# A change to a kernel

A Trainium2 kernel in Tile for eight cores. Each change is traced through the code before it is run; then its result is given, and at the end why.

## The inputs

From the reference program:

~~~python
kernel_name = 'mk_adaln_d1_jaxref_r8_2fb08e'
~~~

The reference program's inputs, by name, type and shape, before any split over the cores:

~~~text
L0_attn_x: bfloat16 [8, 1024, 128]
L0_attn_enc_q: bfloat16 [8, 128, 16]
L0_attn_enc_v: bfloat16 [8, 128, 16]
L0_attn_metric_w1: bfloat16 [128, 64]
L0_attn_metric_b1: bfloat16 [64]
L0_attn_metric_w2: bfloat16 [64, 128]
L0_attn_metric_b2: bfloat16 [128]
L0_attn_base_metric: bfloat16 [8, 16]
L0_attn_hebb_U: bfloat16 [8, 16, 4]
L0_attn_hebb_V: bfloat16 [8, 4, 16]
L0_attn_decoder: bfloat16 [128, 128]
L0_ffn_Wr: bfloat16 [8, 128]
L0_ffn_A: bfloat16 [8, 64, 128]
L0_ffn_Bw: bfloat16 [8, 128, 64]
L0_c: bfloat16 [8, 128]
L0_wmod: bfloat16 [128, 768]
~~~

## The kernel

This version passes the check below. Parts that the changes do not touch are left out, as marked.

~~~python
from contextlib import ExitStack
import numpy as np
import concourse.bass as bass
from concourse import mybir
D = mybir.dt
A = mybir.AluOpType
F = mybir.ActivationFunctionType
X = mybir.AxisListType.X
NH, HD, T, DM = 8, 16, 1024, 128
BIG = 60000.0
SC = 0.25
CHUNKS = ((0, 1, 2), (3,))
def input_shard_spec():
    s = ("core_a", "core_b", "hbm")
    return {"L0_attn_x": (s, None, None), "L0_c": (s, None)}
def _tables():
    p = np.arange(128)
    cols, parts = {}, []
    off = 0
    def add(name, arr):
        nonlocal off
        arr = np.asarray(arr, dtype=np.float64)
        cols[name] = (off, arr.shape[1])
        parts.append(arr)
        off += arr.shape[1]
# ... lines 26 to 29 left out
    add("mask", np.tile(np.concatenate([prev, np.zeros((128, 32)), cur], 1), (1, 4)))
# ... lines 31 to 56 left out
def _layers():
    for p in (1, 2, 4, 8, 16):
        k = p
        while k >= 1:
            yield p, k
            k //= 2
def kernel(tc, ins, outs):
    nc = tc.nc
    V, S, G, P = nc.vector, nc.scalar, nc.gpsimd, nc.tensor
    f16, f32, bf = D.float16, D.float32, D.bfloat16
    out = outs[0]
    big, cols, sm = _tables()
    NB = big.shape[1]
# ... lines 70 to 73 left out
    LNEXP = "natural_log_exp_and_others"
    with ExitStack() as es:
        sb = es.enter_context(tc.sbuf_pool(name="sb", bufs=1))
        pp = ExitStack()
        ps = pp.enter_context(tc.tile_pool(name="ps", bufs=8, space=bass.MemoryType.PSUM, reuse_waits="tile"))
        def bank(dt=f32, name="bk"):
            return ps.tile([128, 512 if dt == f32 else 1024], dt, name=name, tag="bk")
        def tl(shape, dt, name, **kw):
            return sb.tile(shape, dt, name=name, **kw)
# ... lines 83 to 128 left out
        def cst(name):
            o, n = cols[name]
            return cb[:, o:o + n]
        ident = ident_t[:]
        FT = tl([128, 8, 2, 4, 32], f16, "FT")
# ... lines 134 to 146 left out
        ET = mybir.EngineType
# ... lines 148 to 155 left out
        mcol = tl([128, 6], f32, "mcol")
        m1 = tl([128, 2], f32, "m1")
        ca1, cb1 = m1[:, 0:1], m1[:, 1:2]
        sa16 = tl([128, 1], f16, "sa16")
        wq1 = tl([128, 128], f16, "wq1")
        wqc = tl([128, 128], f16, "wqc")
        qrow = tl([128, 128], f16, "qrow")
        st = tl([128, 8, 6], f32, "st")
        mv = tl([128, 8, 2], f32, "mv")
        lv = tl([128, 8], f32, "lv")
        rstd = tl([128, 8], f32, "rstd")
        xT = tl([128, 8, 128], bf, "xT")
        xn = tl([128, 8, 128], f16, "xn")
        hT = tl([128, 64 + T], f16, "hT")
        qt = tl([128, 8, 128], f16, "qt")
        qtm = tl([128, 4, 128], f16, "qtm")
        xc = tl([128, 8, 128], f16, "xc")
        modp = bank(name="modp")
        def bs(k):
            V.bn_stats(st[:, k, :], x8[:, k, :])
        def ba(k):
            V.bn_aggr(mv[:, k, :], st[:, k, :])
        def mkxn(E_, k):
            E_.tensor_scalar(xn[:, k, :], x8[:, k, :], mv[:, k, 0:1], rstd[:, k:k + 1], A.subtract, A.mult)
        G.tensor_copy(wvec[:, 0:1], cs[:, 3:4])
        warm = bank(name="warm")
        sbk = {}
        with tc.manual_schedule(engines={ET.DVE, ET.PE, ET.Activation, ET.Pool}):
            S.activation(ec[:], ccol[:], F.Exp, scale=-1.0)
            def vpz(g):
                G.memset(vp[:, g:g + 8].rearrange("p b h e -> p (b h e)").bitcast(f32), 0.0)
# ... lines 187 to 194 left out
            def xtr(hf):
                xp_ = bank(name="xp_")
                for k in range(4 * hf, 4 * hf + 4):
                    P.matmul(xp_[:, 128 * (k % 4):128 * (k % 4) + 128], lhsT=x8[:, k, :], rhs=ident, start=True, stop=True)
                return xp_
            def xte(hf, xp_):
                S.activation(xT[:, 4 * hf:4 * hf + 4, :], xp_[:].rearrange("p (k n) -> p k n", k=4), F.Copy)
            def rsd(a, b):
                S.activation(lv[:, a:b], mv[:, a:b, 1], F.Ln, bias=cs[:, 1:2])
                S.activation(rstd[:, a:b], lv[:, a:b], F.Exp, scale=-0.5)
            xp0 = xtr(0)
            xte(0, xp0)
            V.tensor_tensor(scol[:], ec[:], ccol[:], A.mult)
            for j in range(2):
                P.matmul(modp[:, j:j + 1], lhsT=wmod[:, 128 * j:128 * j + 128], rhs=scol[:], start=True, stop=True)
            bs(2)
            bs(3)
            ba(2)
            ba(3)
            bs(4)
            V.tensor_scalar(m1[:, 0:1], modp[:, 1:2], 1.0, None, A.add)
            V.tensor_copy(sa16[:], modp[:, 0:1])
            V.tensor_copy(mcol[:, 0:2], modp[:, 0:2])
            bs(5)
            V.tensor_scalar(wq1[:], wqf, ca1, None, A.mult)
            ba(4)
            ba(5)
            rsd(0, 4)
            wqp = bank(name="wqp")
            P.matmul(wqp[:, 128:256], lhsT=sa16[:].to_broadcast([128, 128]), rhs=wqf, start=True, stop=True)
            P.matmul(wqp[:, 0:128], lhsT=cen[:], rhs=wq1[:], start=True, stop=True)
            S.activation(wqc[:], wqp[:, 0:128], F.Copy)
            S.activation(qrow[:], wqp[:, 128:256], F.Copy)
            xp1 = xtr(1)
            xte(1, xp1)
            bs(6)
            bs(7)
            ba(6)
            ba(7)
            rsd(4, 8)
            G.tensor_copy(b1f[:], b1[:])
            G.tensor_scalar(b2s[:], bmr[:].rearrange("o h e -> o (h e)"), 10.0, None, A.mult)
            G.tensor_tensor(b2s[:], b2s[:], b2r[:], A.add)
            G.tensor_copy(bb[:, 0, :], b2s[:])
            bbi = G.tensor_tensor(bb[:, 1, :], b2s[:], bb[:, 0, :], A.subtract)
            mkxn(G, 5)
            pts = []
            for j in range(2):
                pts.append(bank(name="pt"))
                for k in range(4):
                    P.matmul(pts[j][:, 128 * k:128 * k + 128], lhsT=xT[:, 4 * j + k, :], rhs=wqc[:], start=True, stop=True)
            for k in range(5):
                V.scalar_tensor_tensor(qt[:, k, :], pts[k // 4][:, 128 * (k % 4):128 * (k % 4) + 128], rstd[:, k:k + 1], qrow[:], A.mult, A.add)
            for k in range(5, 8):
                S.activation(qtm[:, k - 4, :], pts[1][:, 128 * (k - 4):128 * (k - 4) + 128], F.Copy, scale=rstd[:, k:k + 1])
            S.preload_act_table_set("gelu_and_others")
            V.tensor_scalar(qt[:, 0:5, :], qt[:, 0:5, :], 0.0, None, A.max)
            V.tensor_tensor(qt[:, 5:8, :], qtm[:, 1:4], qrow[:].unsqueeze(1).to_broadcast([128, 3, 128]), A.add)
            V.tensor_scalar(qt[:, 5:8, :], qt[:, 5:8, :], 0.0, None, A.max)
            zp = bank(name="zp")
            for k in range(8):
                P.matmul(zp[:, 0:1], lhsT=qt[:, k, :], rhs=wvec[:], start=(k == 0), stop=(k == 7))
            sig = tl([128, 1], f16, "sig")
            V.tensor_copy(sig[:], zp[:, 0:1])
            P.matmul(zp[0:64, 1:2], lhsT=w1[:], rhs=sig[:], start=True, stop=True)
            gel = tl([64, 1], f16, "gel")
            S.activation(gel[:], zp[0:64, 1:2], F.Gelu, bias=b1f[:])
            S.preload_act_table_set(LNEXP)
            mp = bank(name="mp")
            for j in range(2):
                P.matmul(mp[:, 0:128], lhsT=ones1[:], rhs=bb[:, j, :], start=(j == 0), stop=False)
            P.matmul(mp[:, 0:128], lhsT=gel[:].to_broadcast([64, 128]), rhs=w2[:], start=False, stop=True)
            for j in range(2, 6):
                P.matmul(modp[:, j:j + 1], lhsT=wmod[:, 128 * j:128 * j + 128], rhs=scol[:], start=True, stop=True)
            for k in range(5):
                mkxn(V, k)
            V.tensor_copy(mcol[:, 2:6], modp[:, 2:6])
            V.tensor_scalar(m1[:, 1:2], mcol[:, 4:5], 1.0, None, A.add)
            ua = tl([128, 128], f32, "ua")
            mps = tl([128, 128], f32, "mps")
            u0 = tl([128, 128], f32, "u0")
            V.tensor_copy(mps[:], mp[:, 0:128])
            V.scalar_tensor_tensor(ua[:], mps[:], -1.0, mps[:], A.mult, A.min)
            V.tensor_scalar(u0[:], mps[:], 0.1, 0.0, A.mult, A.max)
            S.activation(ua[:], ua[:], F.Exp, scale=0.1)
            S.activation(ua[:], ua[:], F.Ln, bias=1.0)
            V.tensor_tensor(ua[:], ua[:], u0[:], A.add)
            S.activation(ua[:], ua[:], F.Ln, scale=SC * SC)
            srow = tl([128, 128], f16, "srow")
            srow_ins = S.activation(srow[:], ua[:], F.Exp, scale=0.5)
            for k in (6, 7):
                mkxn(G, k)
            ub = tl([128, 8, 4], f16, "ub")
            G.tensor_tensor(ub[:], hu[:].unsqueeze(1).to_broadcast([128, 8, 4]), cst("m32").rearrange("p (h k) -> p h k", h=8), A.mult)
            g2 = mcol[:, 2:6:3]
            gsg = tl([128, 2], f32, "gsg")
            gab = tl([128, 2], f32, "gab")
            gcol = tl([128, 2], f16, "gcol")
            G.tensor_scalar(gsg[:], g2, -1.0, None, A.mult)
            G.tensor_scalar(gab[:, 1:2], g2[:, 1:2], gsg[:, 1:2], None, A.max)
            G.tensor_scalar(gab[:, 0:1], g2[:, 0:1], gsg[:, 0:1], None, A.max)
            G.tensor_scalar(gab[:], gab[:], 0.25, None, A.max)
            G.tensor_scalar(gsg[:], g2, 0.0, 2.0, A.is_ge, A.mult)
            G.tensor_scalar(gsg[:], gsg[:], -1.0, None, A.add)
            G.tensor_tensor(gcol[:], gsg[:], gab[:], A.mult)
            cps = tl([128, 130], f16, "cps")
            G.tensor_scalar(cps[:, 0:128], cst("cent"), cb1, None, A.mult)
            G.tensor_copy(cps[:, 128:129], mcol[:, 3:4])
            for g in range(8, 32, 8):
                vpz(g)
            for k in range(8):
                G.tensor_scalar(xc[:, k, :], x8[:, k, :], mv[:, k, 0:1], None, A.subtract)
            for hq in range(4):
                sbk[0, hq] = bank(name="sp_")
                P.matmul(sbk[0, hq][:, 0:384], lhsT=ident, rhs=cst("mask"), start=True, stop=False, skip_group_check=True)
            for _ in range(8):
                P.matmul(warm[:], lhsT=ident, rhs=qt[:, 0:4, :].rearrange("p k n -> p (k n)"), start=True, stop=True)
        qc = tl([128, T], f16, "qc")
        gt = tl([128, T], f16, "gt")
# ... lines 314 to 318 left out
        def fmul(a, n):
            bs = slice(a, a + n)
            fq = FT[:, bs].rearrange("p b t q e -> p b (t q) e")
            V.tensor_tensor(fq[:, :, :, 0:16], qt[:, bs, :].rearrange("p b (h e) -> p b h e", e=16), srow[:].rearrange("p (h e) -> p h e", e=16).unsqueeze(1).to_broadcast([128, n, 8, 16]), A.mult)
            S.activation(sq[:, bs], fq[:, :, :, 0:16], F.Square)
        def fred(a, n):
            bs = slice(a, a + n)
            V.tensor_reduce(nn[:, bs], sq[:, bs], X, A.add)
        def fhl(j):
            js = slice(4 * j, 4 * j + 4)
            fq = FT[:, js].rearrange("p b t q e -> p b (t q) e")
            nb_ = nn[:, js].unsqueeze(3).to_broadcast([128, 4, 8, 2])
            V.tensor_copy(fq[:, :, :, 16:20:2], nb_)
            V.tensor_tensor(fq[:, :, :, 17:20:2], nb_, fq[:, :, :, 16:20:2], A.subtract)
        def ftr(u):
            fps[u] = [bank(f16, name="fp") for _ in range(2 if u == 0 else 1)]
            for f_ in fps[u]:
                for b in range(2):
                    for t in range(2):
                        P.transpose(f_[:, 256 * t + 128 * b:256 * t + 128 * b + 128], FT[:, 2 * u + b, t].rearrange("p q e -> p (q e)"), ident)
        def fev(u, kind):
            fv = fps[u][-1 if kind else 0][:, 0:512].rearrange("p (t n) -> p t n", t=2)
            o = 256 * u
            dst = lt[:, :, o:o + 256] if kind else ft[:, :, 64 + o:320 + o]
            sc_, bi_ = cs[:, 4 + 2 * kind:5 + 2 * kind], cs[:, 5 + 2 * kind:6 + 2 * kind]
            if u == 3 or (u == 0 and kind):
                S.activation(dst, fv, F.Identity, bias=bi_, scale=sc_)
            else:
                V.tensor_scalar(dst, fv, sc_, bi_, A.mult, A.add)
        R = [16 * len(c) for c in CHUNKS]
        K = [tl([128, 96, R[c]], f16, f"K{c}") for c in range(2)]
        EE = [tl([128, 96, R[c]], f16, f"EE{c}") for c in range(2)]
        nbuf = [[tl([128, 64, R[c]], f16, f"n{c}{i}") for i in range(2)] for c in range(2)]
        def layer(c, li, rs, src, dst, defer=False):
            ops = []
            def tt(o, a, b, op):
                ops.append(lambda: V.tensor_tensor(o, a, b, op))
            def cp(o, a):
                ops.append(lambda: V.tensor_copy(o, a))
            emit_layer(c, li, rs, src, dst, tt, cp)
            if not defer:
                for f in ops:
                    f()
            return ops
        def emit_layer(c, li, rs, src, dst, tt, cp):
# ... lines 364 to 375 left out
            def fl(ap):
                if len(ap.shape) == 5:
                    return ap.rearrange("p b m k r -> p b m (k r)") if rs == slice(0, R[c]) else ap
                return ap.rearrange("p b k r -> p b (k r)") if rs == slice(0, R[c]) else ap
            for a_, b_, x_, y_ in prs:
                tt(fl(x_), fl(a_), fl(b_), A.min)
                tt(fl(y_), fl(a_), fl(b_), A.max)
            if k != p:
                assert rs == slice(0, R[c])
                n = 2 * p // k
                se = src[:, 0:64, :].rearrange("p (b n k) r -> p b n (k r)", n=n, k=k)
                de = dst[:, 0:64, :].rearrange("p (b n k) r -> p b n (k r)", n=n, k=k)
                cp(de[:, :, 0::n - 1], se[:, :, 0::n - 1])
        LAY = list(_layers())
        def kmin(c, rs):
            V.tensor_tensor(K[c][:, 0:32, rs], K[c][:, 0:32, rs], K[c][:, 64:96, rs], A.min)
        def scores(c, ul):
            u = CHUNKS[c][ul]
            bks = [sbk[u, hq] if (u, hq) in sbk else bank(name="sp_") for hq in range(4)]
            for hq in range(4):
                if (u, hq) in sbk:
                    continue
                P.matmul(bks[hq][:, 0:384], lhsT=ident, rhs=cst("mask"), start=True, stop=False, skip_group_check=True)
            for t in range(2):
                for bpl in range(2):
                    for s in range(4):
                        for hq in range(4):
                            pr = slice(32 * hq, 32 * hq + 32)
                            g = 8 * u + 4 * bpl + s
                            o = 96 * (2 * t + bpl)
                            P.matmul(bks[hq][32 * s:32 * s + 32, o:o + 96], lhsT=lt[pr, t, 32 * g:32 * g + 32], rhs=ft[pr, t, 32 * g:32 * g + 96], start=False, stop=True, skip_group_check=True)
            return bks
        def sevac(c, ul, bks, hqs, E_):
            rs = slice(16 * ul, 16 * ul + 16)
            kv = K[c][:, :, rs].rearrange("p c (b t q) -> p q t b c", t=2, q=4)
            for hq in hqs:
                src = bks[hq][:, 0:384].rearrange("p (t b c) -> p t b c", t=2, b=2)
                if E_ is S:
                    last = S.activation(kv[:, hq], src, F.Relu)
                else:
                    last = V.tensor_scalar(kv[:, hq], src, 0.0, None, A.max)
            return last
        def first(ul):
            rs = slice(16 * ul, 16 * ul + 16)
            kmin(0, rs)
            layer(0, 0, rs, K[0], nbuf[0][0])
        with tc.issue_after(srow_ins.ins), tc.manual_schedule(engines={ET.DVE, ET.PE, ET.Activation}):
# ... lines 423 to 437 left out
            fev(1, 1)
            ftr(2)
            sevac(0, 0, b0, range(4), S)
            b1_ = scores(0, 1)
            ftr(3)
            fev(2, 0)
            fev(2, 1)
            sevac(0, 1, b1_, range(4), S)
            first(0)
            b2_ = scores(0, 2)
            sevac(0, 2, b2_, range(4), S)
            first(1)
            fev(3, 0)
            fev(3, 1)
            layer(0, 1, slice(0, 32), nbuf[0][0], nbuf[0][1])
            first(2)
            layer(0, 1, slice(32, 48), nbuf[0][0], nbuf[0][1])
            b3_ = scores(1, 0)
            last = sevac(1, 0, b3_, range(4), S)
        def expop(c, ul):
            rs = slice(16 * ul, 16 * ul + 16)
            d = tl([128, 64, 16], f32, "dd", tag="dd", bufs=2)
            yield S.activation(d[:], K[c][:, 0:64, rs], F.Ln, bias=cs[:, 0:1], scale=1.0 / (SC * SC))
            yield S.activation(d[:], d[:], F.Exp, scale=0.5)
            S.activation(EE[c][:, 0:64, rs], d[:], F.Exp, scale=-1.0)
            G.tensor_tensor(EE[c][:, 64:96, rs], EE[c][:, 0:32, rs], cst("mc").unsqueeze(2).to_broadcast([128, 32, 16]), A.mult)
            yield G.tensor_tensor(EE[c][:, 0:32, rs], EE[c][:, 0:32, rs], EE[c][:, 64:96, rs], A.subtract)
        st_ = {}
        qsc = tl([128, 8, 8, 16], f16, "qsc")
        def pieces1():
            for hf in range(2):
                tp = bank(f16, name="tp")
                for k in range(4):
                    P.transpose(tp[:, 128 * k:128 * k + 128], xn[:, 4 * hf + k, :], ident)
                S.activation(hT[:, 64 + 512 * hf:64 + 512 * hf + 512], tp[:, 0:512], F.Identity, bias=mcol[:, 0:1], scale=ca1)
                if hf == 0:
                    G.tensor_copy(hT[:, 0:64], hT[:, 64:65].to_broadcast([128, 64]))
                yield
            for hf in range(2):
                tp = bank(f16, name="tp")
                for k in range(4):
                    P.transpose(tp[:, 128 * k:128 * k + 128], qt[:, 4 * hf + k, :], ident)
                S.activation(qc[:, 512 * hf:512 * hf + 512], tp[:, 0:512], F.Copy)
                yield
            for gq in range(8):
                pv = bank(name="pv")
                for b in range(4):
                    g = 4 * gq + b
                    P.matmul(pv[0:96, 128 * b:128 * b + 128], lhsT=hT[:, 32 * g:32 * g + 96], rhs=wvf, start=True, stop=True)
                vv = vp[0:96, 4 * gq:4 * gq + 4].rearrange("p b (a two) (x e) -> p (b a) (two x) e", two=2, x=2)[:, :, 0:4:3, :]
                S.activation(vv, pv[0:96, :].rearrange("p (ba two e) -> p ba two e", two=2, e=16), F.Relu)
                yield
            pb = bank(name="pb")
            fbv = fb[:].rearrange("h (j e) r -> h j (e r)", j=4)
            for j in range(4):
                P.matmul(pb[:, 128 * j:128 * j + 128], lhsT=fbv[:, j, :], rhs=ident, start=True, stop=True)
            S.activation(bt[:], pb[:].rearrange("p (j d) -> p j d", j=4), F.Copy)
            yield
            pa = bank(name="pa")
            for j in range(4):
                P.matmul(pa[:, 128 * j:128 * j + 128], lhsT=fa[:, j, :], rhs=ident, start=True, stop=True)
            S.activation(at[:], pa[:].rearrange("p (j d) -> p j d", j=4), F.Copy)
            yield
            for j in range(4):
                pj = bank(name="pj")
                P.matmul(pj[:, 0:129], lhsT=at[:, j, :], rhs=cps[:, 0:129], start=True, stop=True)
                S.activation(ap_[:, j, 0:129], pj[:, 0:129], F.Copy)
            yield
            for ul in (1, 2, 0):
                yield from expop(0, ul)
            qs = tl([128, T], f16, "qs")
            nqt = bank(name="nqt")
            for j in range(2):
                S.activation(qs[:, 512 * j:512 * j + 512], qc[:, 512 * j:512 * j + 512], F.Square, scale=1.0 / 16)
                for b in range(4 * j, 4 * j + 4):
                    P.matmul(nqt[:, 8 * b:8 * b + 8], lhsT=qs[:, 128 * b:128 * b + 128], rhs=cst("h8"), start=True, stop=True)
                yield
            nqs = tl([128, 64], f32, "nqs")
            S.activation(nqs[:], nqt[:, 0:64], F.Copy)
            rqe = tl([128, 64], f32, "rqe")
            S.activation(rqe[:], nqt[:, 0:64], F.Ln, bias=cs[:, 2:3], scale=256.0)
            S.activation(rqe[:], rqe[:], F.Exp, scale=-0.5)
            G.tensor_scalar(nqs[:], nqs[:], 0.04 / 256, 0.1, A.is_gt, A.mult)
            rqt = tl([128, 8, 8], f16, "rqt")
            G.tensor_tensor(rqt[:].rearrange("p b h -> p (b h)"), rqe[:], nqs[:], A.mult)
            for j in range(2):
                js = slice(4 * j, 4 * j + 4)
                G.tensor_tensor(qsc[:, js], qt[:, js, :].rearrange("p b (h e) -> p b h e", e=16), rqt[:, js].unsqueeze(3).to_broadcast([128, 4, 8, 16]), A.mult)
            yield
        def gtpiece():
            qsT = tl([128, T], f16, "qsT")
            for hf in range(2):
                tp = bank2("xx", f16)
                for k in range(4):
                    P.transpose(tp[:, 128 * k:128 * k + 128], qsc[:, 4 * hf + k].rearrange("p h e -> p (h e)"), ident)
                S.activation(qsT[:, 512 * hf:512 * hf + 512], tp[:, 0:512], F.Copy)
            for j in range(2):
                sl = slice(512 * j, 512 * j + 512)
                hh = bank2("yp")
                P.matmul(hh[:], lhsT=hm[:].rearrange("p h e -> p (h e)"), rhs=qsT[:, sl], start=True, stop=True)
                S.activation(gt[:, sl], hh[:], F.Copy)
        def pieces2():
            yield from expop(1, 0)
        at = tl([128, 4, 128], f16, "at")
        bt = tl([128, 4, 128], f16, "bt")
        ap_ = tl([128, 4, 130], f16, "ap_")
        ut = tl([32, 128], f16, "ut")
        hm0 = tl([128, 16], f32, "hm0")
        hm = tl([128, 8, 16], f16, "hm")
        wrt = tl([128, 8], f16, "wrt")
        wrp = tl([128, 8], f16, "wrp")
        sbwr = tl([1, 8], f32, "sbwr")
        grow = tl([128, 256], f32, "grow")
        ga_r, gb_r = grow[:, 0:128], grow[:, 128:256]
        decg = tl([128, 128], f16, "decg")
        dsum = tl([128, 1], f32, "dsum")
        djk = tl([128, 128], f32, "djk")
        decp = tl([128, 128], f16, "decp")
        q0 = tl([128, 4], f16, "q0")
        n0 = tl([128, 4], f32, "n0")
        o0 = tl([128, 1], f16, "o0")
# ... lines 559 to 562 left out
        pq1 = pieces1()
        def fill(n=1, it=None):
            for _ in range(n):
                next(it or pq1, None)
        def gates1():
            fill(1)
            up = bank(f16, name="up")
            P.transpose(up[0:32, 0:128], ub[:].rearrange("p h k -> p (h k)"), ident)
            S.activation(ut[:], up[0:32, 0:128], F.Copy)
            wrt_p = bank(name="wrt_p")
            P.matmul(wrt_p[:, 0:8], lhsT=wr[:], rhs=ident[0:8, 0:8], start=True, stop=True)
            S.activation(wrt[:], wrt_p[:, 0:8], F.Copy)
            mrow = bank(name="mrow")
            for j in range(2):
                P.matmul(mrow[:, 128 * j:128 * j + 128], lhsT=gcol[:, j:j + 1].to_broadcast([128, 128]), rhs=ident, start=True, stop=True)
            S.activation(grow[:], mrow[:, 0:256], F.Copy)
            G.tensor_tensor(decg[:], dec[:], ga_r, A.mult)
            hp_ = bank(name="hp_")
            P.matmul(hp_[:, 0:16], lhsT=ut[:], rhs=hv[:], start=True, stop=True)
            S.activation(hm0[:], hp_[:, 0:16], F.Copy)
            G.tensor_tensor(hm[:], hm0[:].unsqueeze(1).to_broadcast([128, 8, 16]), cst("hblk").rearrange("p (h e) -> p h e", h=8), A.mult)
            wps = bank(name="wps")
            P.matmul(wps[:, 0:8], lhsT=cps[:, 0:128], rhs=wrt[:], start=True, stop=True)
            P.matmul(wps[0:1, 8:16], lhsT=cps[:, 128:129], rhs=wrt[:], start=True, stop=True)
            S.activation(wrp[:], wps[:, 0:8], F.Copy)
            S.activation(sbwr[:], wps[0:1, 8:16], F.Copy)
            fill(1)
            v0p = bank(name="v0p")
            P.matmul(v0p[:, 0:1], lhsT=wvf, rhs=hT[:, 64:65], start=True, stop=True)
            P.matmul(v0p[:, 1:2], lhsT=wqf, rhs=hT[:, 64:65], start=True, stop=True)
# ... lines 593 to 599 left out
            S.activation(n0[:, 0:2], v0p[:, 2:4], F.Copy)
            S.activation(n0[:, 2:3], n0[:, 2:3], F.Exp, scale=-0.5)
            G.tensor_scalar(n0[:, 0:1], n0[:, 0:1], 0.04 / 256, 0.1, A.is_gt, A.mult)
            G.tensor_tensor(n0[:, 0:1], n0[:, 0:1], n0[:, 1:2], A.mult)
            G.tensor_tensor(n0[:, 0:1], n0[:, 0:1], n0[:, 2:3], A.mult)
            G.tensor_tensor(n0[:, 0:1], n0[:, 0:1], q0[:, 0:1], A.add)
            G.tensor_tensor(o0[:], n0[:, 0:1], q0[:, 1:2], A.mult)
            fill(3)
            P.matmul(v0p[:, 4:5], lhsT=decp[:], rhs=o0[:], start=True, stop=False)
            P.matmul(v0p[:, 4:5], lhsT=xc[:, 0, :], rhs=ident[:, 0:1], start=False, stop=True)
            S.activation(x0s[:], v0p[:, 4:5], F.Square)
            S.activation(x0[:], v0p[:, 4:5], F.Copy)
            fill(1)
            lg = bank(name="lg")
            P.matmul(lg[0:1, 8:9], lhsT=x0s[:], rhs=onesb[:], start=True, stop=True)
            P.matmul(lg[0:1, 0:8], lhsT=x0[:], rhs=wrp[:], start=True, stop=True)
# ... lines 616 to 621 left out
        def gates():
            m8 = tl([1, 8], f32, "m8")
            V.max(m8[:], l1[:])
            msk = tl([1, 8], f32, "msk")
            G.tensor_scalar(msk[:], l1[:], m8[:, 1:2], None, A.is_ge)
            ls = tl([1, 8], f32, "ls")
            G.tensor_scalar(ls[:], l1[:], m8[:, 0:1], None, A.subtract)
            S.activation(ls[:], ls[:], F.Exp)
            fill(1)
            ex = tl([1, 8], f32, "ex")
            G.tensor_tensor(ex[:], ls[:], msk[:], A.mult)
            sm1 = tl([1, 1], f32, "sm1")
            ej = tl([1, 8], f32, "ej")
            S.activation(ej[:], ex[:], F.Copy, accum_out=sm1[:])
            fill(1)
            S.activation(sm1[:], sm1[:], F.Ln)
            S.activation(sm1[:], sm1[:], F.Exp, scale=-1.0)
            gv = tl([1, 8], f16, "gv")
            S.activation(gv[:], ex[:], F.Copy, scale=sm1[:])
            fill(1)
            gp = bank(name="gp")
            for j in range(2):
                P.matmul(gp[:, 0:4], lhsT=hsel[:, j, :], rhs=gv[:, j:8:2], start=(j == 0), stop=(j == 1))
            gc = tl([128, 4], f32, "gc")
            S.activation(gc[:], gp[:, 0:4], F.Copy)
            btg = tl([128, 4, 128], f16, "btg")
            for j in range(4):
                S.activation(btg[:, j, :], bt[:, j, :], F.Copy, scale=gc[:, j:j + 1])
            fill(1)
            m2p = bank(name="m2p")
            for j in range(4):
                P.matmul(m2p[:, 0:128], lhsT=ap_[:, j, 0:128], rhs=btg[:, j, :], start=(j == 0), stop=False)
            P.matmul(m2p[:, 0:128], lhsT=cps[:, 0:128], rhs=ident, start=False, stop=True)
            k2p = bank(name="k2p")
            for j in range(4):
                P.matmul(k2p[0:1, 0:128], lhsT=ap_[:, j, 128:129], rhs=btg[:, j, :], start=(j == 0), stop=False)
            P.matmul(k2p[0:1, 0:128], lhsT=cps[:, 128:129], rhs=ident, start=False, stop=True)
            k2 = tl([1, 128], f16, "k2")
            m2f = tl([128, 128], f32, "m2f")
            S.activation(m2f[:], m2p[:, 0:128], F.Copy)
            G.tensor_tensor(m2c[:], m2f[:], gb_r, A.mult)
            S.activation(k2[:], k2p[0:1, 0:128], F.Copy)
            P.matmul(k2p[:, 128:256], lhsT=ones1[:], rhs=k2[:], start=True, stop=True)
            k2b = tl([128, 128], f32, "k2b")
            fill(1)
            S.activation(k2b[:], k2p[:, 128:256], F.Copy)
            G.tensor_tensor(k2b[:], k2b[:], gb_r, A.mult)
            st_["k2b"] = k2b
        m2c = tl([128, 128], f16, "m2c")
        xk = tl([128, 8, 128], f16, "xk")
        oT = tl([128, T], f16, "oT")
        ob = tl([128, 4, 2, 128], bf, "ob")
        W = [tl([128, R[c] // 4, 96, 4], f16, f"W{c}") for c in range(2)]
        thr = [tl([128, R[c]], f16, f"thr{c}") for c in range(2)]
        def net(c):
# ... lines 677 to 679 left out
            for li, (p, k) in enumerate(LAY):
                dst = nbuf[c][bi]
                bi ^= 1
                if not (li < 2 and c == 0):
                    ops += layer(c, li, slice(0, Rr), cur, dst, True)
                cur = dst
            f0 = nbuf[c][bi]
            ops.append(lambda: V.tensor_tensor(f0[:, 0:32, :], cur[:, 0:32, :], cur[:, 32:64, :][:, ::-1, :], A.min))
            ops.append(lambda: V.tensor_tensor(f0[:, 32:48, :], f0[:, 0:16, :], f0[:, 16:32, :], A.max))
            ops.append(lambda: V.tensor_tensor(f0[:, 48:56, :], f0[:, 32:40, :], f0[:, 40:48, :], A.max))
            ops.append(lambda: V.tensor_reduce(thr[c][:], f0[:, 48:56, :].rearrange("p c r -> p r c"), X, A.max))
            ops.append(lambda: V.tensor_tensor(cur[:], K[c][:, 0:64, :], thr[c][:].unsqueeze(1).to_broadcast([128, 64, Rr]), A.is_le))
            return ops, cur
        def wmul(E_, c, M, rs):
            def b4(ap):
                return ap.rearrange("p c (b r) -> p c b r", r=4)
            wv_ = W[c][:, rs.start // 4:rs.stop // 4].rearrange("p b c r -> p c b r")
            E_.tensor_tensor(wv_[:, 0:64], b4(M[:, :, rs]), b4(EE[c][:, 0:64, rs]), A.mult)
            E_.tensor_tensor(wv_[:, 64:96], b4(M[:, 0:32, rs]), b4(EE[c][:, 64:96, rs]), A.mult)
        def ties(M):
            ct = tl([128, 32, 8], f16, "ct")
            mr = M[:, :, 0:8]
            G.tensor_tensor(ct[:], mr[:, 0:32], mr[:, 32:64], A.add)
            n = 16
            while n:
                G.tensor_tensor(ct[:, 0:n], ct[:, 0:n], ct[:, n:2 * n], A.add)
                n //= 2
            eq = tl([128, 8], f16, "eq")
            G.tensor_tensor(eq[:], K[0][:, 32, 0:8], thr[0][:, 0:8], A.subtract)
            G.tensor_scalar(eq[:], eq[:], 0.0, None, A.is_equal)
            G.tensor_scalar(ct[:, 0], ct[:, 0], -32.0, None, A.add)
            G.tensor_tensor(eq[:], eq[:], ct[:, 0], A.mult)
            G.tensor_tensor(eq[:], eq[:], EE[0][:, 32, 0:8], A.mult)
            wt0 = W[0][:, 0:2, 32, :]
            G.tensor_tensor(wt0, wt0, eq[:].rearrange("p (b r) -> p b r", r=4), A.subtract)
        evs = [tl([128, 8, 256], bf, f"ev{u}") for u in range(4)]
        ps2 = None
        def bank2(tag, dt=f32, bufs=2, name=None):
            return ps2.tile([128, 512 if dt == f32 else 1024], dt, name=name or tag, tag=tag, bufs=bufs)
        def Tr(u, g):
            c, ul = (0, u) if u < 3 else (1, 0)
            if g == 0:
                st_["wt", u] = tl([96, 16, 128], f16, "wt", bufs=2)
            wt = st_["wt", u]
            tp = bank2("wtp", f16)
            for r in range(8):
                P.transpose(tp[0:96, 128 * r:128 * r + 128], W[c][:, 4 * ul + 2 * g + r // 4, :, r % 4], ident)
            src = tp[0:96, :].rearrange("p (r t) -> p r t", r=8)
            S.activation(wt[:, 8 * g:8 * g + 8, :], src, F.Copy)
        def Dn(u):
            wt = st_["wt", u]
            dc = bank2("dc")
            dn, cx = dc[:, 0:256], dc[:, 256:512]
            for h in range(NH):
                hp, h2 = h // 2, h % 2
                P.matmul(dn[32 * hp:32 * hp + 32, :].rearrange("p (b t) -> p b t", b=2), lhsT=cst("onesd")[0:96, 32 * h2:32 * h2 + 32], rhs=wt[:, h:16:8, :], start=(h2 == 0), stop=(h2 == 1))
            for bpl in range(2):
                for s in range(4):
                    g = 8 * u + 4 * bpl + s
                    o = 128 * bpl + 32 * s
                    for h2 in range(2):
                        for hp in range(4):
                            h = 2 * hp + h2
                            P.matmul(cx[32 * hp:32 * hp + 32, o:o + 32], lhsT=vp[0:96, g, h, :], rhs=wt[:, 8 * bpl + h, 32 * s:32 * s + 32], start=(h2 == 0), stop=(h2 == 1), skip_group_check=True)
            rc = tl([128, 256], f32, "rc", bufs=2)
            S.activation(rc[:], dn, F.Ln, bias=cs[:, 0:1])
            S.activation(rc[:], rc[:], F.Exp, scale=-1.0)
            st_["cx", u], st_["rc", u] = cx, rc
        def Rr_(u):
            tsl = slice(256 * u, 256 * u + 256)
            E_ = V if u == 3 else G
            t1 = tl([128, 256], f16, "t1", bufs=2)
            V.tensor_tensor(t1[:], st_["cx", u], st_["rc", u][:], A.mult)
            E_.tensor_tensor(t1[:], t1[:], gt[:, tsl], A.add)
            E_.tensor_tensor(oT[:, tsl], t1[:], qc[:, tsl], A.mult)
        def Xs(u):
            tsl = slice(256 * u, 256 * u + 256)
            xx = bank2("xx")
            xtp, x1p = xx[:, 0:256], xx[:, 256:512]
            P.matmul(xtp, lhsT=decp[:], rhs=oT[:, tsl], start=True, stop=False, skip_group_check=True)
            for k in range(2):
                P.matmul(xx[:, 128 * k:128 * k + 128], lhsT=xc[:, 2 * u + k, :], rhs=ident, start=False, stop=True, skip_group_check=True)
            for k in range(2):
                o = slice(256 + 128 * k, 256 + 128 * k + 128)
                P.matmul(xx[:, o], lhsT=oT[:, 256 * u + k:256 * u + 256:2], rhs=decg[:], start=True, stop=False, skip_group_check=True)
                P.matmul(xx[:, o], lhsT=ident, rhs=xk[:, 2 * u + k, :], start=False, stop=True, skip_group_check=True)
            x1T = tl([128, 256], f16, "x1T", bufs=2)
            x1s = tl([128, 256], bf, "x1s", bufs=2)
            S.activation(x1s[:], xtp, F.Square)
            if u == 3:
                V.tensor_copy(x1T[:], xtp)
            else:
                S.activation(x1T[:], xtp, F.Copy)
            st_["x", u] = (x1T, x1s, x1p)
        def Vs(u):
            x1T, x1s, x1p = st_["x", u]
            yp = bank2("yp")
            for k in range(2):
                P.matmul(yp[:, 256 + k:257 + k], lhsT=x1s[:, k:256:2], rhs=onesb[:], start=True, stop=True)
            rs = tl([128, 2], f32, "rs", bufs=2)
            for k in range(2):
                P.matmul(yp[:, 128 * k:128 * k + 128], lhsT=x1T[:, k:256:2], rhs=m2c[:], start=True, stop=True)
            S.activation(rs[:], yp[:, 256:258], F.Ln, bias=cs[:, 1:2], scale=1.0 / 128)
            S.activation(rs[:], rs[:], F.Exp, scale=-0.5)
            ys = tl([128, 2, 128], f32, "ys", bufs=2)
            if u == 3:
                S.activation(ys[:], x1p.rearrange("p (k d) -> p k d", k=2), F.Copy)
                for k in range(2):
                    V.scalar_tensor_tensor(ob[:, u, k, :], yp[:, 128 * k:128 * k + 128], rs[:, k:k + 1], ys[:, k, :], A.mult, A.add)
            else:
                for k in range(2):
                    S.activation(ys[:, k, :], yp[:, 128 * k:128 * k + 128], F.Copy, scale=rs[:, k:k + 1])
                st_["y", u] = (ys, x1p)
        def Ob(u):
            ys, x1p = st_["y", u]
            V.tensor_tensor(ob[:, u].rearrange("p k d -> p (k d)"), ys[:].rearrange("p k d -> p (k d)"), x1p, A.add)
        def send(u):
            rs = cc.sems[u]
            cc.remote_dma_broadcast_einops(evs[u][:], ob[:, u].rearrange("p k d -> p (k d)"), remote_sem=rs, repeat="R p f -> S p R f")
            cc.wait_inc(rs, 16, acquire=[evs[u][:]])
            o_ = out[:, 256 * u:256 * u + 256, :].rearrange("r (p k) d -> p r (k d)", k=2)
            nc.sync.dma_start(out=o_[:, 0:4], in_=evs[u][:, 0:4, :])
            nc.sync.dma_start(out=o_[:, 4:8], in_=evs[u][:, 4:8, :])
        def TrB(hb):
            if hb == 0:
                st_["wt", 3] = tl([96, 16, 128], f16, "wt", bufs=2)
            wt = st_["wt", 3]
            tp = bank2("wtp", f16)
            for r in range(8):
                P.transpose(tp[0:96, 128 * r:128 * r + 128], W[1][:, 2 * hb + r // 4, :, r % 4], ident)
            src = tp[0:96, :].rearrange("p (r t) -> p r t", r=8)
            V.tensor_copy(wt[:, 8 * hb:8 * hb + 5, :], src[:, 0:5])
            S.activation(wt[:, 8 * hb + 5:8 * hb + 8, :], src[:, 5:8], F.Copy)
        def DnB(hb):
            wt = st_["wt", 3]
            dc = bank2("dc")
            dn, cx = dc[:, 0:128], dc[:, 128:256]
            for h in range(NH):
                hp, h2 = h // 2, h % 2
                P.matmul(dn[32 * hp:32 * hp + 32, :], lhsT=cst("onesd")[0:96, 32 * h2:32 * h2 + 32], rhs=wt[:, 8 * hb + h, :], start=(h2 == 0), stop=(h2 == 1))
            for s in range(4):
                g = 24 + 4 * hb + s
                for h2 in range(2):
                    for hp in range(4):
                        h = 2 * hp + h2
                        P.matmul(cx[32 * hp:32 * hp + 32, 32 * s:32 * s + 32], lhsT=vp[0:96, g, h, :], rhs=wt[:, 8 * hb + h, 32 * s:32 * s + 32], start=(h2 == 0), stop=(h2 == 1), skip_group_check=True)
            rc = tl([128, 128], f32, f"rcB{hb}")
            S.activation(rc[:], dn, F.Ln, bias=cs[:, 0:1])
            S.activation(rc[:], rc[:], F.Exp, scale=-1.0)
            st_["cx", 3, hb], st_["rc", 3, hb] = cx, rc
        def RB(hb):
            tsl = slice(768 + 128 * hb, 896 + 128 * hb)
            t1 = tl([128, 128], f16, f"t1B{hb}")
            V.tensor_tensor(t1[:], st_["cx", 3, hb], st_["rc", 3, hb][:], A.mult)
            V.tensor_tensor(t1[:], t1[:], gt[:, tsl], A.add)
            V.tensor_tensor(oT[:, tsl], t1[:], qc[:, tsl], A.mult)
        def XB(hb):
            t0 = 768 + 128 * hb
            ph = slice(64 * hb, 64 * hb + 64)
            xx = bank2("xx")
            P.matmul(xx[:, 0:128], lhsT=decp[:], rhs=oT[:, t0:t0 + 128], start=True, stop=False, skip_group_check=True)
            P.matmul(xx[:, 0:128], lhsT=xc[:, 6 + hb, :], rhs=ident, start=False, stop=True, skip_group_check=True)
            x1T = tl([128, 128], f16, f"x1TB{hb}")
            x1s = tl([128, 128], bf, f"x1sB{hb}")
            S.activation(x1s[:], xx[:, 0:128], F.Square)
            V.tensor_copy(x1T[:], xx[:, 0:128])
            st_["x", 3, hb] = (x1T, x1s)
        def VB(hb):
            x1T, x1s = st_["x", 3, hb]
            t0 = 768 + 128 * hb
            ph = slice(64 * hb, 64 * hb + 64)
            yp = bank2("yp")
            xp = bank2("dc")
            for k in range(2):
                o = slice(128 * k, 128 * k + 128)
                P.matmul(xp[ph, o], lhsT=oT[:, t0 + k:t0 + 128:2], rhs=decg[:], start=True, stop=False)
                P.matmul(xp[ph, o], lhsT=ident[:, ph], rhs=xk[:, 6 + k, :], start=False, stop=True)
# ... lines 857 to 862 left out
            S.activation(rs[ph, :], yp[ph, 256:258], F.Ln, bias=cs[ph, 1:2], scale=1.0 / 128)
            S.activation(rs[ph, :], rs[ph, :], F.Exp, scale=-0.5)
            S.activation(ys[ph, :], xp[ph, 0:256], F.Copy)
            for k in range(2):
                V.scalar_tensor_tensor(ob[ph, 3, k, :], yp[ph, 128 * k:128 * k + 128], rs[ph, k:k + 1], ys[ph, 128 * k:128 * k + 128], A.mult, A.add)
        def sendB(hb):
            ph = slice(64 * hb, 64 * hb + 64)
            rs = cc.sems[3 + hb]
            cc.remote_dma_broadcast_einops(evs[3][ph], ob[ph, 3].rearrange("p k d -> p (k d)"), remote_sem=rs, repeat="R p f -> S p R f")
            cc.wait_inc(rs, 16, acquire=[evs[3][ph]])
            o_ = out[:, 768:1024, :].rearrange("r (p k) d -> p r (k d)", k=2)
            nc.sync.dma_start(out=o_[ph], in_=evs[3][ph])
        def background():
            with tc.issue_after(l1i.ins):
                for ul in range(3):
                    expo(0, ul)
        opsA, MA = net(0)
        opsB, MB = net(1)
        with tc.manual_schedule(engines={ET.DVE, ET.PE, ET.Activation, ET.Pool}):
            gates1()
            for i, f in enumerate(opsA):
                if i == 14:
                    gates()
                    kmin(1, slice(0, 16))
                    fill(100)
                f()
        pp.close()
        ps2 = es.enter_context(tc.tile_pool(name="ps2", bufs=1, space=bass.MemoryType.PSUM, reuse_waits="tile"))
        cc = es.enter_context(tc.collective(replica_groups=[list(range(8))], shared_outs=[e_[:] for e_ in evs], sems=5))
        nb = [0]
        def dve(n):
            for f in opsB[nb[0]:nb[0] + n]:
                f()
            nb[0] += n
        with tc.manual_schedule(engines={ET.DVE, ET.PE, ET.Activation, ET.Pool}):
            for ul in (1, 2, 0):
                wmul(V, 0, MA, slice(16 * ul, 16 * ul + 16))
            ties(MA)
            p2 = pieces2()
            def mkxk(j):
                G.tensor_tensor(xk[:, 4 * j:4 * j + 4, :], xb[:, 4 * j:4 * j + 4, :], st_["k2b"][:].unsqueeze(1).to_broadcast([128, 4, 128]), A.add)
            mkxk(0)
            Tr(1, 0)
            Tr(1, 1)
            Dn(1)
            gtpiece()
            Tr(2, 0)
            Tr(2, 1)
            Dn(2)
            Tr(0, 0)
            dve(11)
            Rr_(1)
            mkxk(1)
            Tr(0, 1)
            Xs(1)
            fill(1, p2)
            Dn(0)
            dve(11)
            Rr_(2)
            Vs(1)
            fill(1, p2)
            dve(9)
            Rr_(0)
            Ob(1)
            send(1)
            Xs(2)
            Vs(2)
            fill(1, p2)
            dve(7)
            Ob(2)
            send(2)
            Xs(0)
            Vs(0)
            dve(8)
            Ob(0)
            send(0)
            dve(100)
            wmul(V, 1, MB, slice(0, 8))
            wmul(V, 1, MB, slice(8, 16))
            TrB(0)
            TrB(1)
            DnB(0)
            DnB(1)
            RB(0)
            RB(1)
            XB(0)
            XB(1)
            VB(0)
            sendB(0)
            VB(1)
            sendB(1)
~~~

## The check

Each version is built for the chip and then run in the instruction-level simulator with its race detector on. The run must end, and the outputs must be finite and agree with the reference within bounds. A version can fail by a data race, a semaphore race, a deadlock, NaN or inf, wrong values, a read of memory that it has not written, or a refusal by the build. The simulator fills memory that was never written with NaN and refuses most reads of bytes that still belong to an earlier tile. Tile gives a tile its slot at its first write; tiles of one tag take their slots in the order in which the code first writes them, while other ready work may be reordered; a deadlock over slots is found when the kernel is built.

## Change 1, to the kernel above

~~~diff
--- before.py
+++ after.py
@@ -238,15 +238,16 @@
             G.tensor_copy(bb[:, 0, :], b2s[:])
             bbi = G.tensor_tensor(bb[:, 1, :], b2s[:], bb[:, 0, :], A.subtract)
             mkxn(G, 5)
-            pts = []
-            for j in range(2):
-                pts.append(bank(name="pt"))
-                for k in range(4):
-                    P.matmul(pts[j][:, 128 * k:128 * k + 128], lhsT=xT[:, 4 * j + k, :], rhs=wqc[:], start=True, stop=True)
+            pts = {}
+            for k0, k1 in ((0, 4), (4, 5), (5, 8)):
+                pt = bank(name="pt")
+                for k in range(k0, k1):
+                    pts[k] = pt[:, 128 * (k - k0):128 * (k - k0) + 128]
+                    P.matmul(pts[k], lhsT=xT[:, k, :], rhs=wqc[:], start=True, stop=True)
             for k in range(5):
-                V.scalar_tensor_tensor(qt[:, k, :], pts[k // 4][:, 128 * (k % 4):128 * (k % 4) + 128], rstd[:, k:k + 1], qrow[:], A.mult, A.add)
+                V.scalar_tensor_tensor(qt[:, k, :], pts[k], rstd[:, k:k + 1], qrow[:], A.mult, A.add)
             for k in range(5, 8):
-                S.activation(qtm[:, k - 4, :], pts[1][:, 128 * (k - 4):128 * (k - 4) + 128], F.Copy, scale=rstd[:, k:k + 1])
+                S.activation(qtm[:, k - 4, :], pts[k], F.Copy, scale=rstd[:, k:k + 1])
             S.preload_act_table_set("gelu_and_others")
             V.tensor_scalar(qt[:, 0:5, :], qt[:, 0:5, :], 0.0, None, A.max)
             V.tensor_tensor(qt[:, 5:8, :], qtm[:, 1:4], qrow[:].unsqueeze(1).to_broadcast([128, 3, 128]), A.add)
@@ -266,23 +267,24 @@
             P.matmul(mp[:, 0:128], lhsT=gel[:].to_broadcast([64, 128]), rhs=w2[:], start=False, stop=True)
             for j in range(2, 6):
                 P.matmul(modp[:, j:j + 1], lhsT=wmod[:, 128 * j:128 * j + 128], rhs=scol[:], start=True, stop=True)
-            for k in range(5):
+            for k in range(3):
                 mkxn(V, k)
-            V.tensor_copy(mcol[:, 2:6], modp[:, 2:6])
-            V.tensor_scalar(m1[:, 1:2], mcol[:, 4:5], 1.0, None, A.add)
             ua = tl([128, 128], f32, "ua")
             mps = tl([128, 128], f32, "mps")
             u0 = tl([128, 128], f32, "u0")
             V.tensor_copy(mps[:], mp[:, 0:128])
             V.scalar_tensor_tensor(ua[:], mps[:], -1.0, mps[:], A.mult, A.min)
             V.tensor_scalar(u0[:], mps[:], 0.1, 0.0, A.mult, A.max)
+            V.tensor_copy(mcol[:, 2:6], modp[:, 2:6])
+            mkxn(V, 3)
+            V.tensor_scalar(m1[:, 1:2], mcol[:, 4:5], 1.0, None, A.add)
             S.activation(ua[:], ua[:], F.Exp, scale=0.1)
             S.activation(ua[:], ua[:], F.Ln, bias=1.0)
             V.tensor_tensor(ua[:], ua[:], u0[:], A.add)
             S.activation(ua[:], ua[:], F.Ln, scale=SC * SC)
             srow = tl([128, 128], f16, "srow")
             srow_ins = S.activation(srow[:], ua[:], F.Exp, scale=0.5)
-            for k in (6, 7):
+            for k in (4, 6, 7):
                 mkxn(G, k)
             ub = tl([128, 8, 4], f16, "ub")
             G.tensor_tensor(ub[:], hu[:].unsqueeze(1).to_broadcast([128, 8, 4]), cst("m32").rearrange("p (h k) -> p h k", h=8), A.mult)
@@ -459,9 +461,12 @@
             d = tl([128, 64, 16], f32, "dd", tag="dd", bufs=2)
             yield S.activation(d[:], K[c][:, 0:64, rs], F.Ln, bias=cs[:, 0:1], scale=1.0 / (SC * SC))
             yield S.activation(d[:], d[:], F.Exp, scale=0.5)
-            S.activation(EE[c][:, 0:64, rs], d[:], F.Exp, scale=-1.0)
+            yield S.activation(EE[c][:, 0:64, rs], d[:], F.Exp, scale=-1.0)
+            if c == 0:
+                esplit(c, rs)
+        def esplit(c, rs):
             G.tensor_tensor(EE[c][:, 64:96, rs], EE[c][:, 0:32, rs], cst("mc").unsqueeze(2).to_broadcast([128, 32, 16]), A.mult)
-            yield G.tensor_tensor(EE[c][:, 0:32, rs], EE[c][:, 0:32, rs], EE[c][:, 64:96, rs], A.subtract)
+            G.tensor_tensor(EE[c][:, 0:32, rs], EE[c][:, 0:32, rs], EE[c][:, 64:96, rs], A.subtract)
         st_ = {}
         qsc = tl([128, 8, 8, 16], f16, "qsc")
         def pieces1():
@@ -524,13 +529,14 @@
                 js = slice(4 * j, 4 * j + 4)
                 G.tensor_tensor(qsc[:, js], qt[:, js, :].rearrange("p b (h e) -> p b h e", e=16), rqt[:, js].unsqueeze(3).to_broadcast([128, 4, 8, 16]), A.mult)
             yield
-        def gtpiece():
-            qsT = tl([128, T], f16, "qsT")
+        qsT = tl([128, T], f16, "qsT")
+        def gtT():
             for hf in range(2):
                 tp = bank2("xx", f16)
                 for k in range(4):
                     P.transpose(tp[:, 128 * k:128 * k + 128], qsc[:, 4 * hf + k].rearrange("p h e -> p (h e)"), ident)
                 S.activation(qsT[:, 512 * hf:512 * hf + 512], tp[:, 0:512], F.Copy)
+        def gtH():
             for j in range(2):
                 sl = slice(512 * j, 512 * j + 512)
                 hh = bank2("yp")
@@ -741,10 +747,13 @@
                         for hp in range(4):
                             h = 2 * hp + h2
                             P.matmul(cx[32 * hp:32 * hp + 32, o:o + 32], lhsT=vp[0:96, g, h, :], rhs=wt[:, 8 * bpl + h, 32 * s:32 * s + 32], start=(h2 == 0), stop=(h2 == 1), skip_group_check=True)
+            st_["cx", u], st_["dn", u] = cx, dn
+        def rcS(u):
+            dn = st_["dn", u]
             rc = tl([128, 256], f32, "rc", bufs=2)
             S.activation(rc[:], dn, F.Ln, bias=cs[:, 0:1])
             S.activation(rc[:], rc[:], F.Exp, scale=-1.0)
-            st_["cx", u], st_["rc", u] = cx, rc
+            st_["rc", u] = rc
         def Rr_(u):
             tsl = slice(256 * u, 256 * u + 256)
             E_ = V if u == 3 else G
@@ -885,6 +894,7 @@
                     gates()
                     kmin(1, slice(0, 16))
                     fill(100)
+                    fill(100, pieces2())
                 f()
         pp.close()
         ps2 = es.enter_context(tc.tile_pool(name="ps2", bufs=1, space=bass.MemoryType.PSUM, reuse_waits="tile"))
@@ -898,40 +908,42 @@
             for ul in (1, 2, 0):
                 wmul(V, 0, MA, slice(16 * ul, 16 * ul + 16))
             ties(MA)
-            p2 = pieces2()
             def mkxk(j):
                 G.tensor_tensor(xk[:, 4 * j:4 * j + 4, :], xb[:, 4 * j:4 * j + 4, :], st_["k2b"][:].unsqueeze(1).to_broadcast([128, 4, 128]), A.add)
             mkxk(0)
             Tr(1, 0)
             Tr(1, 1)
+            gtT()
             Dn(1)
-            gtpiece()
+            rcS(1)
+            gtH()
             Tr(2, 0)
             Tr(2, 1)
             Dn(2)
-            Tr(0, 0)
             dve(11)
             Rr_(1)
+            Tr(0, 0)
+            rcS(2)
             mkxk(1)
+            esplit(1, slice(0, 16))
+            Xs(1)
             Tr(0, 1)
-            Xs(1)
-            fill(1, p2)
-            Dn(0)
-            dve(11)
+            dve(15)
             Rr_(2)
             Vs(1)
-            fill(1, p2)
-            dve(9)
-            Rr_(0)
+            Dn(0)
+            rcS(0)
+            dve(3)
             Ob(1)
             send(1)
             Xs(2)
+            dve(5)
+            Rr_(0)
             Vs(2)
-            fill(1, p2)
-            dve(7)
+            Xs(0)
+            dve(6)
             Ob(2)
             send(2)
-            Xs(0)
             Vs(0)
             dve(8)
             Ob(0)
~~~

### Trace

1. The diff, in its own order.
 - Hunk 1: the `pt` PSUM tiles (tag `bk`, pool `ps`, `bufs=8`) go from two to three, for k 0-3, 4 and 5-7; `pts` becomes a dict of slices.
 - Hunk 2: `mkxn` for k=3 moves later on V and k=4 goes to G; the reads `mcol[:, 2:6]` and `m1[:, 1:2]` move behind the `mps`/`ua`/`u0` group.
 - Hunk 3: `expop` yields after its third activation; the two G operations become `esplit`, called there only for c=0.
 - Hunk 4: `gtpiece` splits into `gtT` (tag `xx`) and `gtH` (tag `yp`); `qsT` is made outside.
 - Hunk 5: the `rc` part of `Dn` becomes `rcS`, with `st_["dn", u]`.
 - Hunk 6: `fill(100, pieces2())` goes into the first gate block.
 - Hunk 7: the tail is reordered and `dve` counts change.

2. Indices of hunk 1. For (0,4) the slices are columns 0 to 511 of one bank; (4,5) takes 0:128; (5,8) takes 0:384. Each stays within 512 fp32. V reads `pts[0..4]`, S reads `pts[5..7]` into `qtm[:, 1..3]`, which `qtm[:, 1:4]` then reads. All eight keys are written before use. V and S formerly shared the second bank; now they do not, so the bank-collision rule is less exposed.

3. Can the ninth live bank stop the PE? First writes in printed order: `xp0`, `modp`, `wqp`, `xp1`, `pt`, `pt`, `pt`, `zp`, `mp`, then four `sbk`, then `warm`. `zp` is the eighth, so all eight slots may be used. `mp` is the ninth and needs one freed slot; `xp0` was released by `xte(0, xp0)`, long before. `modp` is not free there, since `P.matmul(modp[:, j:j + 1]` for j=2..5 follows `mp` on the PE. Were slots taken strictly in turn, `mp` would still meet `xp0`'s slot, and `modp`'s would go to `sbk[0, 0]`, behind those matmuls. Its release is `V.tensor_copy(mcol[:, 2:6], modp[:, 2:6])`, which waits only for them and for `mps`, whose matmuls precede. The remaining `sbk` and `warm` take slots of `wqp`, `xp1` and the `pt` tiles, whose readers all come earlier on S and V. No cycle. Any bank in lines 187 to 194 is not seen, but it would precede these.

4. Hunk 2 on V: `mkxn` 0-2, `mps`, `ua`, `u0`, `mcol`, `mkxn` 3, `m1`, then `ua` add. The add waits for S's two activations, which wait for V's `ua`, earlier. G's `mkxn(G, 4)` reads `x8`, `mv` and `rstd`, all SBUF, and has the form already used for k=5. `xn[:, 4]` is first read by the transposes of `pieces1`, traced later. `g2` reads `mcol` and `cb1` reads `m1[:, 1:2]`, both written earlier in the trace. All eight k still appear once: 0,1,2,3 on V, 5,4,6,7 on G.

5. Does the moved yield lose an `esplit`? For c=0 the yields stay at three per `ul`; the next resume runs `esplit(0, rs)` and continues to the next `ul`. The last one, `ul`=0, runs when the generator goes on to `qs`. `fill(100)` at i=14 exhausts `pq1`, whose yields are far below 100. So all three splits precede `wmul(V, 0, ...)` and `ties`. The name `esplit` is bound before the generator body runs.

6. For c=1, `fill(100, pieces2())` makes three yields and a fourth resume that ends. Ln reads `K[1][:, 0:64, 0:16]`; `kmin(1, slice(0, 16))` stands two lines above and was written by V, so it is the minimum that is read, as formerly. `opsB` reads `K[1]` only, so nothing changes it between. Tag `dd` has two slots; its third and fourth tiles wait for S operations earlier in S's own order. `esplit(1, slice(0, 16))` runs after `mkxk(1)`, writes `EE[1][:, 64:96]` and updates 0:32; the readers are `wmul(V, 1, ...)`, after `dve(100)`. Written exactly once, read after.

7. Tags of `ps2`: `wtp`, `xx`, `yp`, `dc`, two each, eight banks, as before. `xx`: two in `gtT`, released by S copies; then `Xs(1)`, `Xs(2)`, `Xs(0)`. The question is whether `Xs(0)`, now before `Ob(2)`, has a slot: `Xs(1)`'s tile is released by `Ob(1)`, already issued on V before `Xs(2)`; `Xs(2)` holds the other. It closes. `yp`: two in `gtH`, then `Vs(1)`, `Vs(2)`, `Vs(0)`, each released by S's reads.

8. `dc`: `Dn(1)`, `Dn(2)`, `Dn(0)`. The third needs `Dn(1)`'s readers: `rcS(1)` on S and `Rr_(1)` on V, both earlier. `rcS(2)` sits before `Rr_(2)`, `rcS(0)` before `Rr_(0)`, so no `st_["rc", u]` key is missing, and V's read of `cx` depends on S's `rc`, which orders the two readers of one bank.

9. SBUF rotations of two: `wt` for u=0 replaces u=1, whose last reader `Dn(1)` precedes `Tr(0, 0)`. `rc` for 0 replaces 1, read by `Rr_(1)`. `t1` for 0 needs G's reads in `Rr_(1)`, earlier. `x1T`/`x1s` for 0 need `Vs(1)`; `ys` for 0 needs `Ob(1)`. All earlier in their engines' orders. `Xs(1)` reads `xk` 2-3 from `mkxk(0)`; `Xs(2)` reads 4-5 from `mkxk(1)`, traced before it.

10. `Rr_(1)` needs `gt`, written by `gtH` on S ahead of it; `qsT` is written by `gtT` before `gtH`. `qsc` comes from the exhausted `pieces1`. `dve` totals 11+15+3+5+6+8=48, and `dve(100)` takes by slice whatever may be left.

11. Sends: the order stays 1, 2, 0, each after its `Ob`. `Rr_(0)` now follows `send(1)`. Should a wait stand on G's queue, every core's `send(1)` depends on work placed ahead of it, `Rr_(1)`, `Vs(1)` and `Ob(1)` among it, never on `Rr_(0)`, so no ring between cores forms. The semaphores `cc.sems[u]` are unchanged.

12. The riskiest access is `mp`'s first write as the ninth bank, closed by `xte(0, xp0)`; next is `Xs(0)` before `Ob(2)`, closed by `Ob(1)`. Arithmetic is unchanged throughout. The forecast is a pass, with some doubt left for unseen lines.

Verdict before the run: it passes the check (chance of passing: 87 in 100).

### Result

The version passed the check.

## Why change 1 passed

A near version produced NaN or inf:

~~~text
concourse.bass_interp.WorkerFailure: Worker process crashed during simulation: 1 (exit code 1), 2 (exit code 1), 3 (exit code 1), 4 (exit code 1), 5 (exit code 1), 6 (exit code 1), 7 (exit code 1), 8 (exit code 1)
Worker 1 raised bass_rust.NonfiniteError: tp_790 has 16384 nan elements, 25%
(The other workers' errors are in this exception's `raised`, and on stderr.)
~~~

From that version to this one:

~~~diff
--- before.py
+++ after.py
@@ -285,5 +285,5 @@
             srow = tl([128, 128], f16, "srow")
             srow_ins = S.activation(srow[:], ua[:], F.Exp, scale=0.5)
-            for k in (6, 7):
+            for k in (4, 6, 7):
                 mkxn(G, k)
             ub = tl([128, 8, 4], f16, "ub")
~~~

The weak point is `xn[:, 4, :]`. The change cuts V's loop to `for k in range(3): mkxn(V, k)`, adds `mkxn(V, 3)`, and leaves slice 4 to G through `for k in (4, 6, 7): mkxn(G, k)`. With `mkxn(G, 5)` that makes k = 0 to 7, each written once, ahead of `pieces1`.

The near version keeps `for k in (6, 7)`, so no printed line writes `xn[:, 4, :]`. In `pieces1`, `P.transpose(tp[:, 128 * k:128 * k + 128], xn[:, 4 * hf + k, :], ident)` with hf=1, k=0 reads it into `tp[:, 0:128]`. The simulator fills unwritten memory with NaN. One block is 128 × 128 = 16384 elements. The `tp` tile has 128 × 1024 f16 elements, of which four blocks, 65536, are written; 16384 is 25% of those, as the message counts. The message names `tp_790` and not the source line, but the two versions differ only in that tuple of k, and count and share both fit one missing slice.

The rule that decides, that a slice must be written before it is read, comes from the check's own text; every slice of `xn` has its writer in the printed code. What the near version would give on a chip is not shown here; it was not run there.

The trace in hindsight. The forecast was right. Step 4 decided it: it counted the writers of `xn` and found all eight k once, "0,1,2,3 on V, 5,4,6,7 on G", which is exactly what the near version breaks. One label in step 1 is false: it calls `mcol[:, 2:6]` and `m1[:, 1:2]` reads, though the moved V operations write them, as step 4 has it; this does not touch the forecast. Step 3 rested partly on the left-out lines 187 to 194, and step 10 on an `opsB` whose length is partly unprinted. The pass settles the bank count, the `ps2` and SBUF rotations and the late `esplit(1, ...)` for the build and the simulator. Step 12 named `mp`'s slot as riskiest; the near version failed instead at the slice that step 4 had closed.

To carry over. When a loop over slices is split between engines, list every index of the buffer against its one writer and check that each stands before the first reader.
